# A change to a kernel

A Trainium2 kernel in Tile for eight cores. Each change is traced through the code before it is run; then its result is given, and at the end why.

## The inputs

From the reference program:

~~~python
kernel_name = 'mk_metaformer_d1_conv_nhwc512_r4_25d84a'
~~~

The reference program's inputs, by name, type and shape, before any split over the cores:

~~~text
x: bfloat16 [16, 16, 48, 128]
L0_conv_Wq: bfloat16 [128, 128]
L0_conv_Wk: bfloat16 [128, 128]
L0_conv_Wv: bfloat16 [128, 128]
L0_conv_Wo: bfloat16 [128, 128]
L0_conv_rel_pos_bias: bfloat16 [95, 8]
L0_conv_particle_rel_pos_bias: bfloat16 [31, 8]
L0_ffn_Wg: bfloat16 [128, 8]
L0_ffn_W1: bfloat16 [8, 128, 512]
L0_ffn_b1: bfloat16 [8, 512]
L0_ffn_W2: bfloat16 [8, 512, 128]
L0_ffn_b2: bfloat16 [8, 128]
~~~

## The kernel

This version passes the check below.

~~~python
import math
import concourse.bass as bass
import concourse.tile as tile
from concourse import mybir
from concourse.masks import make_identity
BF = mybir.dt.bfloat16
F32 = mybir.dt.float32
ALU = mybir.AluOpType
ACTF = mybir.ActivationFunctionType
NB = 2
T, N, C = 48, 16, 128
L = T * N
TL, TG = 6, 8
NI = 12
MASK = -1.0e30
def input_shard_spec():
    return {"x": (("core_a", "core_b", "hbm"), None, None, None)}
def kernel(tc: tile.TileContext, ins: dict, outs: list) -> None:
    nc = tc.nc
    x, out = ins["x"], outs[0]
    Wq, Wk, Wv, Wo = (ins["L0_conv_" + n] for n in ("Wq", "Wk", "Wv", "Wo"))
    rel, prel = ins["L0_conv_rel_pos_bias"], ins["L0_conv_particle_rel_pos_bias"]
    Wg, W1, b1, W2, b2 = (ins["L0_ffn_" + n] for n in ("Wg", "W1", "b1", "W2", "b2"))
    from contextlib import ExitStack
    with ExitStack() as ctx:
        const = ctx.enter_context(tc.sbuf_pool(name="const", bufs=1))
        work = ctx.enter_context(tc.sbuf_pool(name="work", bufs=2))
        ppool = ctx.enter_context(tc.sbuf_pool(name="ppool", bufs=6))
        hpool = ctx.enter_context(tc.sbuf_pool(name="hpool", bufs=4))
        ps_big = ctx.enter_context(tc.psum_pool(name="ps_big", bufs=2))
        ps_m = ctx.enter_context(tc.psum_pool(name="ps_m", bufs=1))
        m_count = [0]
        m_tags = [["m0", "m1"]]
        def m_tile(shape, dtype, name):
            m_count[0] += 1
            return ps_m.tile(shape, dtype, name=name, tag=m_tags[0][m_count[0] % len(m_tags[0])])
        halves = [True]
        def mm(out, lhsT, rhs, start=True, stop=True):
            for c0 in ((0, 64) if halves[0] else (0,)):
                c = slice(c0, c0 + 64) if halves[0] else slice(0, 128)
                nc.tensor.matmul(out[c], lhsT=lhsT[:, c], rhs=rhs, start=start, stop=stop, skip_group_check=True)
        def tp(out, in_, ident=None):
            ident = identity if ident is None else ident
            for c0 in ((0, 64) if halves[0] else (0,)):
                c = slice(c0, c0 + 64) if halves[0] else slice(0, 128)
                nc.tensor.transpose(out[c], in_[:, c], ident[:])
        ET = mybir.EngineType
        ctx.enter_context(tc.manual_schedule(engines={ET.PE, ET.Activation, ET.DVE, ET.Pool}))
        X = const.tile([128, NB, L], BF, name="X")
        def load_x(eng, b, c0=0, c1=TL * C):
            eng.dma_start(out=X[:, b, c0:c1], in_=x[b].rearrange("n (tg tl) c -> (n tg) (tl c)", tl=TL)[:, c0:c1])
        wq = const.tile([128, 128], BF, name="wq")
        wk = const.tile([128, 128], BF, name="wk")
        wv = const.tile([128, 128], BF, name="wv")
        Tt = const.tile([128, T, 8], BF, name="Tt")
        Pt = const.tile([128, N, 8], BF, name="Pt")
        ra, pa = rel[:, :], prel[:, :]
        def load_tables(eng, h0):
            eng.dma_start(out=Tt[h0 + 16:h0 + 64].rearrange("p t h -> p (t h)"),
                          in_=bass.AP(ra.tensor, ra.offset, [[8, 48], [1, 384]]))
            eng.dma_start(out=Pt[h0:h0 + 16].rearrange("p t h -> p (t h)"),
                          in_=bass.AP(pa.tensor, pa.offset, [[8, 16], [1, 128]]))
        load_x(nc.sync, 0, 0, 384)
        load_x(nc.sync, 0, 384, 768)
        eps1 = const.tile([128, 1], F32, name="eps1")
        Et = const.tile([128, T], BF, name="Et")
        En = const.tile([128, N], BF, name="En")
        maskc = const.tile([128, 4], F32, name="maskc")
        nc.vector.memset(eps1[:], 1e-6)
        for t_ in (Et, En, maskc):
            nc.vector.memset(t_[:], 1.0)
        warm = const.tile([128, 512], BF, name="warm")
        nc.vector.memset(warm[:], 0.0)
        nc.vector.memset(Tt[:], 0.0)
        nc.vector.memset(Pt[:], 0.0)
        load_tables(nc.sync, 64)
        nc.sync.dma_start(out=wk[:], in_=Wk[:, :])
        nc.sync.dma_start(out=wq[:], in_=Wq[:, :])
        nc.sync.dma_start(out=wv[:], in_=Wv[:, :])
        load_tables(nc.sync, 0)
        load_x(nc.sync, 1)
        woa = const.tile([128, 2, 128], BF, name="woa")
        wg = const.tile([128, 8], BF, name="wg")
        b2r = const.tile([128, 128], BF, name="b2r")
        w1 = const.tile([128, 8, 512], BF, name="w1")
        w1raw = const.tile([128, 8, 512], BF, name="w1raw")
        w1last = const.tile([128, 8, 512], BF, name="w1last")
        w2 = const.tile([128, 32, 128], BF, name="w2")
        w1f = w1[:].rearrange("p e f -> p (e f)")
        def late_loads():
            for a in range(4):
                nc.sync.dma_start(out=woa[32 * a:32 * a + 16, :, :],
                                  in_=Wo[:, :].rearrange("(g a e) c -> a e g c", g=2, a=4)[a])
            nc.sync.dma_start(out=wg[:], in_=Wg[:, :])
            nc.sync.dma_start(out=b2r[0:8], in_=b2[:, :])
            wl = W1[:, 127, :]
            nc.sync.dma_start(out=w1last[:], in_=bass.AP(wl.tensor, wl.offset, [[0, 128], [128 * 512, 8], [1, 512]]))
            for e in range(0, 8, 4):
                nc.sync.dma_start(out=w1raw[:, e:e + 4, :], in_=W1[e:e + 4].rearrange("e d f -> d e f"))
            for e in range(0, 8, 4):
                nc.sync.dma_start(out=w2[:, 4 * e:4 * e + 16, :],
                                  in_=W2[e:e + 4].rearrange("e (i p) d -> p (e i) d", p=128))
        mhalf = const.tile([128, 6], F32, name="mhalf")
        ebase = const.tile([128, 6], F32, name="ebase")
        sel4 = const.tile([128, 4], BF, name="sel4")
        onec = const.tile([128, 1], BF, name="onec")
        for t_ in (sel4, onec):
            nc.vector.memset(t_[:], 1.0)
        nc.vector.memset(b2r[:], 0.0)
        nc.vector.memset(mhalf[:], -0.5)
        nc.vector.memset(ebase[:], math.e)
        ident = identity = const.tile([128, 128], BF, name="ident")
        perm = const.tile([128, 128], BF, name="perm")
        def half_consts(h0):
            hs = slice(h0, h0 + 64)
            nc.gpsimd.affine_select(out=Et[hs], in_=Et[hs], pattern=[[1, T]],
                                    compare_op=ALU.is_equal, fill=0.0, base=-63, channel_multiplier=1)
            nc.gpsimd.affine_select(out=En[hs], in_=En[hs], pattern=[[1, N]],
                                    compare_op=ALU.is_equal, fill=0.0, base=-15, channel_multiplier=1)
        def head_mask(h0):
            m = maskc[h0:h0 + 64]
            nc.gpsimd.affine_select(out=m, in_=m, pattern=[[-16, 4]],
                                    compare_op=ALU.is_ge, fill=0.0, base=0, channel_multiplier=1)
            nc.gpsimd.affine_select(out=m, in_=m, pattern=[[16, 4]],
                                    compare_op=ALU.is_ge, fill=0.0, base=15, channel_multiplier=-1)
        def causal(h0):
            hs = slice(h0, h0 + 64)
            nc.gpsimd.affine_select(out=Tt[hs], in_=Tt[hs], pattern=[[-1, T], [0, 8]],
                                    compare_op=ALU.is_ge, fill=MASK, base=63, channel_multiplier=-1)
        QAt = [const.tile([128, 2, L], BF, name=f"qa{b}") for b in range(NB)]
        QA = [[QAt[b][:, g] for g in range(2)] for b in range(NB)]
        KBt = [const.tile([128, 2, 4, NI, 64], BF, name=f"kb{b}") for b in range(NB)]
        KB = [[KBt[b][:, g] for g in range(2)] for b in range(NB)]
        VB = [const.tile([128, NI, 4, 64], BF, name=f"vb{b}") for b in range(NB)]
        qrows = [slice(0, 64), slice(64, 128)]
        brows = [slice(64, 128), slice(0, 64)]
        def onehot_rows(copy, g, parts=(0, 1)):
            r = brows[g]
            o = QA[0][g][r].rearrange("p (t n) -> p t n", n=N)
            if 0 in parts:
                copy(out=o, in_=Et[r].unsqueeze(2).broadcast_to([64, T, N]))
            if 1 in parts:
                copy(out=o[0:16], in_=En[r][0:16].unsqueeze(1).broadcast_to([16, T, N]))
        def bias_rows(eng, g, i0, ni):
            r = brows[g]
            eng.tensor_tensor(
                out=KB[0][g][r, :, i0:i0 + ni, :].rearrange("p a i (tl n) -> p a (i tl) n", n=N),
                in0=Tt[r, 4 * i0:4 * (i0 + ni), 4 * g:4 * g + 4].rearrange("p t a -> p a t").unsqueeze(3).broadcast_to([64, 4, 4 * ni, N]),
                in1=Pt[r, :, 4 * g:4 * g + 4].rearrange("p n a -> p a n").unsqueeze(2).broadcast_to([64, 4, 4 * ni, N]),
                op=ALU.add)
        def vb_static(b, eng):
            for e_, i0 in zip(eng, (0, 6)):
                e_.memset(VB[b][:, i0:i0 + 6], 0.0)
        def vb_ones(b, eng):
            for a2 in range(2):
                eng.memset(VB[b][64 * a2:64 * a2 + 64, :, :, 32 * a2 + 16:32 * a2 + 17], 1.0)
        def ln_stats(src, tg, nt=TL):
            st = work.tile([128, nt, 6], F32, name="st", tag="st" + tg)
            mv = work.tile([128, nt, 2], F32, name="mv", tag="mv" + tg)
            for tl in range(nt):
                nc.vector.bn_stats(out=st[:, tl, :], in_=src[:, tl, :])
            for tl in range(nt):
                nc.vector.bn_aggr(out=mv[:, tl, :], in_=st[:, tl, :])
            return mv
        def ln_rstd(mv, eps, tg, nt=TL):
            rs = work.tile([128, nt], F32, name="rs", tag="rs" + tg)
            ve = work.tile([128, nt], F32, name="ve", tag="ve" + tg)
            nc.vector.tensor_scalar(out=ve[:], in0=mv[:, :, 1], scalar1=eps, scalar2=None, op0=ALU.add)
            nc.gpsimd.tensor_tensor(out=rs[:], in0=ve[:], in1=mhalf[:, 0:nt], op=ALU.pow)
            return rs
        def ln_apply(src, dst, mv, rs, tls=range(TL)):
            for tl in tls:
                nc.vector.tensor_scalar(out=dst[:, tl, :], in0=src[:, tl, :], scalar1=mv[:, tl, 0:1],
                                        scalar2=rs[:, tl:tl + 1], op0=ALU.subtract, op1=ALU.mult)
        def x_tok(b):
            return X[:, b, :].rearrange("p (tl c) -> p tl c", c=C)
        XT = [const.tile([128, L], BF, name=f"XT{b}") for b in range(NB)]
        kT = [const.tile([128, L], BF, name=f"kT{b}") for b in range(NB)]
        def make_xt(b, xn, after=None):
            pt = m_tile([128, TL, 128], BF, "pt")
            for tl in range(TL):
                tp(pt[:, tl, :], xn[:, tl, :], perm)
            if after is not None:
                after()
            xt_out(b, pt)
        def xt_out(b, pt):
            for h in range(2):
                nc.vector.tensor_copy(
                    XT[b][:].rearrange("c (tg tl n) -> c tl tg n", tl=TL, n=N)[:, :, 4 * h:4 * h + 4],
                    pt[:].rearrange("c tl (tg n) -> c tl tg n", n=N)[:, :, 4 * h:4 * h + 4])
        def proj(b, w, h, out=None):
            p = m_tile([128, 384], F32, "pj") if out is None else out
            mm(p, w, XT[b][:, 384 * h:384 * h + 384])
            return p
        def k_out(b, p, h, c0=0, c1=384):
            nc.vector.tensor_copy(kT[b][:, 384 * h + c0:384 * h + c1], p[:, c0:c1])
        def q_out(b, p, c0, n, g, eng):
            r = qrows[g]
            o, i = QA[b][g][r, c0:c0 + n], p[r, 0:n]
            if eng is nc.scalar:
                nc.scalar.mul(out=o, in_=i, mul=0.25)
            else:
                nc.vector.tensor_scalar(out=o, in0=i, scalar1=0.25, scalar2=None, op0=ALU.mult)
        def k_blocks(b, g, i0, ni, src=None, eng=nc.vector):
            r = qrows[g]
            for ua in range(4):
                src = kT[b] if src is None else src
                eng.tensor_scalar(out=KB[b][g][r, ua, i0:i0 + ni, :],
                                  in0=src[r, 64 * i0:64 * (i0 + ni)].rearrange("p (i k) -> p i k", k=64),
                                  scalar1=maskc[r, ua:ua + 1], scalar2=None, op0=ALU.mult)
        def v_proj(b, i0):
            pv = m_tile([128, 6, 4, 16], F32, "pv")
            for i in range(6):
                for a2 in range(2):
                    nc.tensor.matmul(pv[64 * a2:64 * a2 + 64, i], lhsT=XT[b][:, 64 * (i0 + i):64 * (i0 + i) + 64],
                                     rhs=wv[:].rearrange("c (p a e) -> c a p e", a=2, e=16)[:, a2],
                                     start=(i == 0), stop=(i == 5), skip_group_check=True)
            for a2 in range(2):
                r = slice(64 * a2, 64 * a2 + 64)
                nc.vector.tensor_copy(VB[b][r, i0:i0 + 6, :, 32 * a2:32 * a2 + 16], pv[r])
        last_exp = [None]
        NOSYNC = mybir.DependencyInfo(mybir.DependencyClass.NoSync, mybir.DependencyReason.DATA)
        pieces = []
        pos = 0
        for i in range(NI):
            for u in range(2):
                q = 64 * i
                while q < L:
                    n = min(512 - pos % 512, (512 if q < 512 else L) - q)
                    pieces.append((pos, n, i, u, q))
                    pos += n
                    q += n
        total = pos
        first_k, last_k = {}, {}
        ptiles = []
        for t0 in range(0, total, 1024):
            mine = [pc for pc in pieces if t0 <= pc[0] < t0 + 1024]
            lists = [[pc for pc in mine if pc[3] == u] for u in range(2)]
            av = []
            while any(lists):
                av += [l.pop(0) for l in lists if l]
            ptiles.append((t0, min(1024, total - t0), mine, av))
        for tile_ in ptiles:
            for pc in tile_[3]:
                key = (pc[3], pc[4] >= 512)
                first_k.setdefault(key, pc)
                last_k[key] = pc
        lo_end = max(j for j, t_ in enumerate(ptiles) for pc in t_[3] if pc[4] < 512)
        def s_step(b, g, tile_):
            t0, w, mine, _ = tile_
            S = ps_big.tile([128, 1024], F32, name="S", tag="big")
            P = ppool.tile([128, 1024], BF, name="P")
            for (p, n, i, u, q) in mine:
                for a2 in range(2):
                    rows = slice(64 * a2, 64 * a2 + 64)
                    nc.tensor.matmul(S[rows, p - t0:p - t0 + n], lhsT=KB[b][g][:, 2 * u + a2, i, :],
                                     rhs=QA[b][g][:, q:q + n], start=True, stop=True)
            last_exp[0] = nc.scalar.activation(out=P[:, :w], in_=S[:, :w], func=ACTF.Exp)
            return P
        def av_step(b, g, tile_, P, accs):
            t0, w, _, av = tile_
            for pc in av:
                p, n, i, u, q = pc
                hi = q >= 512
                q0 = q - 512 * hi
                nc.tensor.matmul(accs[hi][64 * u:64 * u + 64, q0:q0 + n], lhsT=VB[b][:, i, 2 * g + u, :],
                                     rhs=P[:, p - t0:p - t0 + n], start=first_k[(u, hi)] is pc,
                                     stop=last_k[(u, hi)] is pc, skip_group_check=True)
        YSt = [const.tile([128, 2, L], BF, name=f"ys{b}") for b in range(NB)]
        YS = [[YSt[b][:, g] for g in range(2)] for b in range(NB)]
        def attention_stream(order, stages, ps_acc):
            slots = [(b, g, j) for (b, g) in order for j in range(len(ptiles))]
            accs = {}
            pend = []
            def flush():
                b, g, j, P = pend.pop(0)
                if j == 0:
                    accs[(b, g)] = [ps_acc.tile([128, 512], F32, name="accL", tag="accL")[:],
                                    ps_acc.tile([128, 256], F32, name="accH", tag="accH")[:]]
                a = accs[(b, g)]
                av_step(b, g, ptiles[j], P, a)
                if j == lo_end:
                    nc.vector.tensor_copy(YS[b][g][:, 0:512], a[0])
                if j == len(ptiles) - 1:
                    nc.vector.tensor_copy(YS[b][g][:, 512:768], a[1])
            for k, (b, g, j) in enumerate(slots):
                P = s_step(b, g, ptiles[j])
                pend.append((b, g, j, P))
                while len(pend) > (2 if k > 5 else 3) and not (pend[0][2] == 0 and len(pend) == 3 and k > 5):
                    flush()
                for f in stages.get(k, ()):
                    f()
            while pend:
                flush()
        flag = const.tile([1, NB], mybir.dt.int32, name="flag")
        okc = const.tile([128, NB], F32, name="okc")
        okb = const.tile([128, NB], BF, name="okb")
        SAFE = float(48 * 128)
        def check(b, lt):
            lf = lt[:].rearrange("p g j a -> p (g j a)")
            ge = work.tile([128, 48], F32, name="ge")
            nc.vector.tensor_scalar(out=ge[:], in0=lf, scalar1=1e-25, scalar2=None, op0=ALU.is_ge)
            ok = work.tile([128, 48], F32, name="ok")
            nc.vector.scalar_tensor_tensor(out=ok[:], in0=lf, scalar=1e30, in1=ge[:],
                                           op0=ALU.is_le, op1=ALU.mult, accum_out=okc[:, b:b + 1])
            nc.vector.tensor_copy(okb[:, b:b + 1], okc[:, b:b + 1])
        def count_bad(b):
            pc = m_tile([64, 1], F32, "pc")
            nc.tensor.matmul(pc[:], lhsT=okb[:, b:b + 1].broadcast_to([128, 64]), rhs=onec[:], start=True, stop=True)
            nc.vector.tensor_scalar(out=flag[:, b:b + 1], in0=pc[0:1], scalar1=-1.0, scalar2=SAFE, op0=ALU.mult, op1=ALU.add)
        selh = const.tile([4, 4, 64], BF, name="selh")
        def make_selh():
            nc.gpsimd.memset(selh[:], 1.0)
            nc.gpsimd.affine_select(out=selh[:], in_=selh[:], pattern=[[-1, 4], [0, 64]], compare_op=ALU.is_equal,
                                    fill=0.0, base=0, channel_multiplier=1)
        def attention_with_max(b, s_tile, acc_tile):
            kg = w1raw[:, 0:6, :].rearrange("p e f -> p (e f)").rearrange("p (a i k) -> p a i k", a=4, i=NI)
            vg = w1last[:, 0:3, :].rearrange("p e f -> p (e f)").rearrange("p (i g k) -> p i g k", i=NI, g=1)
            qg = w1last[:, 3:5, :].rearrange("p e f -> p (e f)")[:, 0:L].unsqueeze(1)
            with tc.For_i(0, 2, 1) as g:
                nc.vector.tensor_copy(qg, QAt[b][:, bass.ds(g, 1), :])
                nc.vector.tensor_copy(kg.rearrange("p a i k -> p (a i k)").unsqueeze(1),
                                      KBt[b][:].rearrange("p g a i k -> p g (a i k)")[:, bass.ds(g, 1), :])
                nc.vector.tensor_copy(vg, VB[b][:].rearrange("p i (g u) k -> p i g (u k)", u=2)[:, :, bass.ds(g, 1), :])
                mx = const.tile([128, 6, 4], F32, name="mx", tag="mx")
                nc.vector.memset(mx[:], -3.0e38)
                with tc.For_i(0, NI, 1) as i:
                    for j in range(6):
                        sp = s_tile([128, 4, 64], F32, "sp")
                        nc.tensor.matmul(sp[:], lhsT=qg[:, 0, 128 * j:128 * j + 128],
                                         rhs=kg[:, :, bass.ds(i, 1), :].rearrange("p a i k -> p a (i k)"),
                                         start=True, stop=True)
                        m1 = work.tile([128, 4], F32, name="m1")
                        nc.vector.tensor_reduce(out=m1[:], in_=sp[:], axis=mybir.AxisListType.X, op=ALU.max)
                        nc.vector.tensor_tensor(out=mx[:, j, :], in0=mx[:, j, :], in1=m1[:], op=ALU.max)
                nm = work.tile([128, 6, 4], BF, name="nm")
                nc.vector.tensor_scalar(out=nm[:], in0=mx[:], scalar1=-1.0, scalar2=None, op0=ALU.mult)
                pn = s_tile([4, L], BF, "pn")
                for j in range(6):
                    nc.tensor.transpose(pn[:, 128 * j:128 * j + 128], nm[:, j, :], ident[:])
                nmt = const.tile([4, L], BF, name="nmt", tag="nmt")
                nc.vector.tensor_copy(nmt[:], pn[:])
                ya = const.tile([128, L], F32, name="ya", tag="ya")
                nc.vector.memset(ya[:], 0.0)
                with tc.For_i(0, NI, 1) as i:
                    kbi = work.tile([128, 4, 64], BF, name="kbi")
                    nc.vector.tensor_copy(kbi[:], kg[:, :, bass.ds(i, 1), :].rearrange("p a i k -> p a (i k)"))
                    vbi = work.tile([128, 128], BF, name="vbi")
                    nc.vector.tensor_copy(vbi[:], vg[:, bass.ds(i, 1), 0, :].rearrange("p i k -> p (i k)"))
                    for q0 in (0, 384):
                        acc = acc_tile([128, 512], F32, "gacc")
                        for u in range(2):
                            S = s_tile([128, 512], F32, "fS")
                            P = work.tile([128, 384], BF, name="fP")
                            SS = work.tile([128, 384], F32, name="fSS")
                            nc.tensor.matmul(S[:, 0:384], lhsT=kbi[:, 2 * u:2 * u + 2, :].rearrange("p a k -> p (a k)"),
                                             rhs=qg[:, 0, q0:q0 + 384], start=True, stop=False)
                            nc.tensor.matmul(S[:, 0:384], lhsT=selh[:, 2 * u:2 * u + 2, :].rearrange("p a k -> p (a k)"),
                                             rhs=nmt[:, q0:q0 + 384], start=False, stop=True)
                            nc.vector.tensor_copy(SS[:], S[:, 0:384])
                            nc.scalar.activation(out=P[:], in_=SS[:], func=ACTF.Exp)
                            nc.tensor.matmul(acc[64 * u:64 * u + 64, 0:384], lhsT=vbi[:, 64 * u:64 * u + 64],
                                             rhs=P[:], start=True, stop=True, skip_group_check=True)
                        nc.vector.tensor_tensor(out=ya[:, q0:q0 + 384], in0=ya[:, q0:q0 + 384], in1=acc[:, 0:384], op=ALU.add)
                nc.vector.tensor_copy(YSt[b][:, bass.ds(g, 1), :].rearrange("p g l -> p (g l)"), ya[:])
        X1B = const.tile([128, NB, TL, C], F32, name="X1B")
        b2b = const.tile([128, 128], F32, name="b2b")
        two = const.tile([128, 128], BF, name="two")
        def b2_sum():
            pb2 = m_tile([128, 128], F32, "pb2")
            mm(pb2, two, b2r[:])
            nc.vector.tensor_copy(b2b[:], pb2[:])
        def fold_w1(e):
            nc.gpsimd.tensor_tensor(out=w1[:, e, :], in0=w1raw[:, e, :], in1=w1last[:, e, :], op=ALU.subtract)
            if e == 7:
                nc.sync.dma_start(out=w1[127:128], in_=b1[:, :].unsqueeze(0))
        tiles = [(b, tl) for b in range(NB) for tl in range(TL)]
        sizes = [4, 4, 2, 1, 1]
        chunks = [tiles[sum(sizes[:k]):sum(sizes[:k + 1])] for k in range(len(sizes))]
        XA = [const.tile([128, C], F32, name=f"xa{h}") for h in range(2)]
        WT = [const.tile([128, 2, n, 128], BF, name=f"wt{c}") for c, n in enumerate(sizes)]
        RXs = [const.tile([128, 2, 6, 4, 32], BF, name=f"rx{b}") for b in range(NB)]
        Rs = {}
        def normalizers(b, s_tile=m_tile):
            lt = s_tile([128, 2, 6, 4], F32, "lt")
            for g in range(2):
                for j in range(6):
                    mm(lt[:, g, j, :], YS[b][g][:, 128 * j:128 * j + 128], sel4[:])
            check(b, lt)
            R = work.tile([128, 2, 6, 4], BF, name="R")
            with nc.allow_low_precision("softmax normalizer in bf16"):
                nc.vector.reciprocal(out=R[:], in_=lt[:])
            Rs[b] = R
        def spread(b):
            for g in range(2):
                nc.vector.tensor_copy(RXs[b][:, g], Rs[b][:, g].unsqueeze(3).broadcast_to([128, 6, 4, 32]))
        def fallback(b, s_tile, acc_tile):
            bad = nc.values_load(flag[0:1, b:b + 1], min_val=0, max_val=int(SAFE))
            with tc.If(bad > 0, preferred_fallthrough_block=False):
                was, halves[0] = halves[0], False
                attention_with_max(b, s_tile, acc_tile)
                normalizers(b, s_tile)
                spread(b)
                halves[0] = was
                if b == 1:
                    nc.scalar.activation(out=junk[:, 1:2], in_=eps1[:], func=ACTF.Gelu)
        onesr = const.tile([1, 1024], BF, name="onesr")
        def ones_rows():
            for c, n in enumerate(sizes):
                nc.sync.dma_start(out=WT[c][127:128].rearrange("p k j t -> p (k j t)"), in_=onesr[:, 0:256 * n])
        YN = [[const.tile([128, L], BF, name=f"yn{b}{g}") for g in range(2)] for b in range(NB)]
        def post_norm(b, waits):
            waits = iter(waits)
            for g in range(2):
                for j0 in (0, 3):
                    rb = m_tile([128, 384], F32, "rb")
                    for j in range(3):
                        mm(rb[:, 128 * j:128 * j + 128], RXs[b][:, g, j0 + j].rearrange("p a e -> p (a e)"), ident[:])
                    cs = slice(128 * j0, 128 * j0 + 384)
                    hv = lambda ap: ap.rearrange("p (tg tl n) -> p tg tl n", tl=TL, n=N)
                    nc.vector.tensor_tensor(
                        out=YN[b][g][:].rearrange("p (tl n tg) -> p tg tl n", tl=TL, n=N)[:, 4 * (j0 // 3):4 * (j0 // 3) + 4],
                        in0=hv(YS[b][g][:, cs]), in1=hv(rb[:]), op=ALU.mult)
                    yield next(waits)
        def post_tiles(b, tl0, nt, on_act):
            X1 = work.tile([128, nt, C], F32, name="X1")
            for t0 in range(0, nt, 2):
                po = m_tile([128, 2, C], F32, "po")
                for j in range(2):
                    for g in range(2):
                        mm(po[:, j, :], YN[b][g][:, 128 * (tl0 + t0 + j):128 * (tl0 + t0 + j) + 128], woa[:, g, :],
                           start=g == 0, stop=g == 1)
                nc.vector.tensor_tensor(out=X1[:, t0:t0 + 2, :],
                                        in0=X[:, b, :].rearrange("p (tl c) -> p tl c", c=C)[:, tl0 + t0:tl0 + t0 + 2, :],
                                        in1=po[:], op=ALU.add)
                if t0 + 2 < nt:
                    yield 1
            mv = ln_stats(X1, "b", nt)
            rs = ln_rstd(mv, 1e-5, "b", nt)
            nc.gpsimd.tensor_tensor(out=X1B[:, b, tl0:tl0 + nt], in0=X1[:],
                                    in1=b2b[:].unsqueeze(1).broadcast_to([128, nt, C]), op=ALU.add)
            yield 3
            xn2 = work.tile([128, nt, C], BF, name="xn2")
            ln_apply(X1, xn2, mv, rs, range(nt))
            yield 2 if nt > 2 else 1
            pt = m_tile([128, nt, 128], BF, "pt2")
            for j in range(nt):
                tp(pt[:, j, :], xn2[:, j, :])
            XT2 = work.tile([128, nt, 128], BF, name="XT2")
            nc.vector.tensor_copy(XT2[:], pt[:])
            yield 1
            pg = m_tile([128, nt, 8], F32, "pg")
            for j in range(nt):
                mm(pg[:, j, :], XT2[:, j, :], wg[:])
            m8 = work.tile([128, nt, 8], F32, name="m8")
            for j in range(nt):
                nc.vector.max(out=m8[:, j, :], in_=pg[:, j, :])
            d = work.tile([128, nt], F32, name="d")
            nc.vector.tensor_tensor(out=d[:], in0=m8[:, :, 1], in1=m8[:, :, 0], op=ALU.subtract)
            e = work.tile([128, nt], F32, name="e")
            if on_act:
                nc.scalar.activation(out=e[:], in_=d[:], func=ACTF.Exp)
            else:
                nc.gpsimd.tensor_tensor(out=e[:], in0=ebase[:, 0:nt], in1=d[:], op=ALU.pow)
                yield 2
            pp = work.tile([128, nt], F32, name="pp")
            nc.vector.tensor_scalar(out=d[:], in0=e[:], scalar1=1.0, scalar2=None, op0=ALU.add)
            nc.vector.reciprocal(out=pp[:], in_=d[:])
            wx = work.tile([128, nt, C], BF, name="wx")
            for j in range(nt):
                nc.vector.tensor_scalar(out=wx[:, j, :], in0=xn2[:, j, :], scalar1=pp[:, j:j + 1], scalar2=None, op0=ALU.mult)
            yield 2 if nt > 2 else 1
            pw = m_tile([128, nt, 128], BF, "pw")
            for j in range(nt):
                tp(pw[:, j, :], wx[:, j, :])
            last2 = (b, tl0) == (1, 4)
            if last2:
                for h in range(2):
                    q = slice(64 * h, 64 * h + 64)
                    w0, w1_ = (WT[3 + h][0:127, k, 0, :].rearrange("p (t q) -> p t q", t=2) for k in range(2))
                    nc.vector.tensor_copy(w0, pw[0:127, :, q])
                    nc.vector.tensor_tensor(out=w1_, in0=XT2[0:127, :, q], in1=w0, op=ALU.subtract)
                    for t in range(2):
                        nc.gpsimd.tensor_copy(XA[h][64 * t:64 * t + 64], X1B[q, b, 4 + t, :])
            for c, ch in enumerate(chunks):
                js = [j for j, (bb, tl) in enumerate(ch) if bb == b and tl0 <= tl < tl0 + nt]
                if js and not last2:
                    j, n, o = js[0], len(js), ch[js[0]][1] - tl0
                    nc.vector.tensor_copy(WT[c][0:127, 0, j:j + n, :], pw[0:127, o:o + n, :])
                    nc.vector.tensor_tensor(out=WT[c][0:127, 1, j:j + n, :], in0=XT2[0:127, o:o + n, :],
                                            in1=WT[c][0:127, 0, j:j + n, :], op=ALU.subtract)
            yield 1
        def chain(*gens):
            for g_ in gens:
                yield from g_
        def stepper(gen):
            wait = [0]
            def step():
                if wait[0] > 0:
                    wait[0] -= 1
                if wait[0] == 0:
                    wait[0] = next(gen, 10 ** 9)
            return step
        def out_chunk(c, acc):
            ch, nt = chunks[c], sizes[c]
            if c >= 3:
                return out_half(c - 3, acc)
            runs = []
            for j, (b, tl) in enumerate(ch):
                if runs and runs[-1][1] == b:
                    runs[-1][3] += 1
                else:
                    runs.append([j, b, tl, 1])
            O = const.tile([128, nt, C], BF, name=f"O{c}")
            for j, b, tl, n in runs:
                nc.vector.tensor_tensor(out=O[:, j:j + n, :], in0=acc[:, j:j + n, :],
                                        in1=X1B[:, b, tl:tl + n, :], op=ALU.add)
            every = const.tile([128, 8, nt, C], BF, name=f"every{c}")
            ev = every[:].rearrange("p r j c -> p r (j c)")
            with tc.collective(replica_groups=[list(range(8))], shared_outs=[every[:]], sems=1) as cc:
                (recv,) = cc.sems
                cc.remote_dma_broadcast_einops(ev, O[:].rearrange("p j c -> p (j c)"), remote_sem=recv, repeat="R p f -> S p R f")
                cc.wait_inc(recv, 16, acquire=[every[:]])
            for j, b, tl, n in runs:
                ov = out[:, :, :, :].rearrange("(r b) n (tg tl) c -> b (n tg) r tl c", b=2, tl=TL)[b]
                nc.sync.dma_start(out=ov[:, :, tl:tl + n, :].rearrange("p r tl c -> p r (tl c)"),
                                  in_=every[:, :, j:j + n, :].rearrange("p r j c -> p r (j c)"))
        def out_half(h, acc):
            O = const.tile([128, C], BF, name=f"Oh{h}")
            nc.vector.tensor_tensor(out=O[:], in0=acc[:, 0, :], in1=XA[h][:], op=ALU.add)
            every = const.tile([64, 8, 2, C], BF, name=f"everyh{h}")
            ev = every[:].rearrange("p r t c -> p r (t c)")
            with tc.collective(replica_groups=[list(range(8))], shared_outs=[every[:]], sems=1) as cc:
                (recv,) = cc.sems
                cc.remote_dma_broadcast_einops(ev, O[:], remote_sem=recv, repeat="R (t p) f -> S p R (t f)", sizes={"t": 2})
                cc.wait_inc(recv, 16, acquire=[every[:]])
            ov = out[:, :, :, :].rearrange("(r b) n (tg tl) c -> b (n tg) r tl c", b=2, tl=TL)[1]
            nc.sync.dma_start(out=ov[64 * h:64 * h + 64, :, 4:6, :].rearrange("p r tl c -> p r (tl c)"), in_=ev)
        K_CHECK = 13
        LAG = 4
        def ffn_stream(pre_check, guard, stages, ps_g):
            units = []
            for c, nt in enumerate(sizes):
                steps = [4 // nt] * (8 * nt)
                if c == len(sizes) - 1:
                    steps[-1:] = [2, 1, 1]
                h0 = 0
                for nh in steps:
                    units.append((c, h0, nh))
                    h0 += nh
            accs = {}
            Hs, HSs = {}, {}
            def front(k, slot):
                c, h0, nh = units[k]
                nt = sizes[c]
                pool, tag = (ps_g, "g") if slot % 3 == 2 else (ps_big, "big")
                G = pool.tile([128, nh, 2, nt * 128], F32, name="G", tag=tag)
                wv_ = WT[c][:].rearrange("p k j t -> p (k j t)")
                for h in range(nh):
                    gv = G[:, h].rearrange("p k t -> p (k t)")
                    for q in range(0, 256 * nt, 512):
                        q1 = min(q + 512, 256 * nt)
                        nc.tensor.matmul(gv[:, q:q1], lhsT=w1f[:, 128 * (h0 + h):128 * (h0 + h) + 128],
                                         rhs=wv_[:, q:q1], start=True, stop=True, skip_group_check=True)
                return nc.scalar.activation(out=Hs[k][:], in_=G[:], func=ACTF.Gelu)
            def middle(k):
                if k == len(units) - 1:
                    return
                nc.vector.tensor_tensor(out=HSs[k][:], in0=Hs[k][:, :, 0, :], in1=Hs[k][:, :, 1, :], op=ALU.add)
            def back(k):
                c, h0, nh = units[k]
                nt = sizes[c]
                for h in range(nh):
                    for j in range(nt):
                        ht = h0 + h
                        cs = slice(128 * j, 128 * j + 128)
                        terms = [Hs[k][:, h, 0, cs], Hs[k][:, h, 1, cs]] if k == len(units) - 1 else [HSs[k][:, h, cs]]
                        for i, t in enumerate(terms):
                            nc.tensor.matmul(accs[c][:, j, :], lhsT=t, rhs=w2[:, ht, :], start=(ht == 0 and j == 0),
                                             stop=(ht == 31 and j == nt - 1 and i == len(terms) - 1), skip_group_check=True)
            def tile_h(k):
                c, h0, nh = units[k]
                return hpool.tile([128, nh, 2, sizes[c] * 128], BF, name="H", tag="H")
            def tile_hs(k):
                c, h0, nh = units[k]
                return hpool.tile([128, nh, sizes[c] * 128], BF, name="HS", tag="HS")
            n = len(units)
            for k in range(n + LAG):
                if k < n:
                    Hs[k] = tile_h(k)
                    gi = front(k, k)
                    if k == 0:
                        tc.add_manual_dep(gi.ins, last_exp[0].ins.name, NOSYNC, reason="one table switch")
                if 0 <= k - 2 < n:
                    HSs[k - 2] = tile_hs(k - 2)
                    middle(k - 2)
                if 0 <= k - LAG < n:
                    c, h0, nh = units[k - LAG]
                    if h0 == 0:
                        accs[c] = ps_m.tile([128, sizes[c], 128], F32, name="facc", tag="m1" if c in (0, 1, 3) else "m0")
                    back(k - LAG)
                    if h0 + nh == 32:
                        out_chunk(c, accs[c])
                if k < len(pre_check):
                    pre_check[k]()
                if k == K_CHECK:
                    guard()
                for k0, step in stages:
                    if k >= k0:
                        step()
        junk = work.tile([128, 2], F32, name="junk")
        nc.scalar.activation(out=junk[:, 0:1], in_=eps1[:], func=ACTF.Sqrt)
        half_consts(64)
        half_consts(0)
        head_mask(0)
        nc.gpsimd.memset(perm[:], 1.0)
        nc.gpsimd.affine_select(out=perm[:].rearrange("p (tg n) -> p tg n", n=N), in_=perm[:].rearrange("p (tg n) -> p tg n", n=N),
                                pattern=[[-1, TG], [-8, N]], compare_op=ALU.is_equal, fill=0.0, base=0, channel_multiplier=1)
        vb_static(0, (nc.vector, nc.gpsimd))
        causal(64)
        bias_rows(nc.gpsimd, 0, 0, 4)
        att = tc.psum_pool(name="ps_acc", bufs=1)
        ps_acc = att.__enter__()
        fill_ps = ps_big.tile([128, 256], F32, name="fill", tag="big")
        def warm_up(k, n=256):
            for _ in range(k):
                nc.tensor.matmul(fill_ps[:, 0:n], lhsT=warm[:, 0:128], rhs=warm[:, 0:n], start=True, stop=True)
        warm_up(76, 72)
        onehot_rows(nc.scalar.copy, 0)
        onehot_rows(nc.vector.tensor_copy, 1, (0,))
        xn0 = work.tile([128, TL, C], BF, name="xn", tag="xn")
        sd0 = work.tile([128, TL], F32, name="sd0")
        rs0 = work.tile([128, TL], F32, name="rs0")
        nm0 = work.tile([128, 2], F32, name="nm0")
        mv0 = []
        for h in range(2):
            hs = slice(3 * h, 3 * h + 3)
            mv0.append(ln_stats(x_tok(0)[:, hs], f"0{h}", 3))
            nc.scalar.activation(out=sd0[:, hs], in_=mv0[h][:, :, 1], func=ACTF.Sqrt, bias=eps1[:, 0:1])
        for h in range(2):
            hs = slice(3 * h, 3 * h + 3)
            last = 3 * h + 2
            nc.vector.reciprocal(out=rs0[:, hs], in_=sd0[:, hs])
            nc.vector.scalar_tensor_tensor(out=nm0[:, h:h + 1], in0=mv0[h][:, 2, 0:1], scalar=-1.0,
                                           in1=rs0[:, last:last + 1], op0=ALU.mult, op1=ALU.mult)
            for tl in (3 * h, 3 * h + 1):
                nc.vector.tensor_scalar(out=xn0[:, tl, :], in0=x_tok(0)[:, tl, :], scalar1=mv0[h][:, tl - 3 * h, 0:1],
                                        scalar2=rs0[:, tl:tl + 1], op0=ALU.subtract, op1=ALU.mult)
            nc.scalar.activation(out=xn0[:, last, :], in_=x_tok(0)[:, last, :], func=ACTF.Identity,
                                 scale=rs0[:, last:last + 1], bias=nm0[:, h:h + 1])
        nc.scalar.activation(out=junk[:, 1:2], in_=eps1[:], func=ACTF.Exp)
        onehot_rows(nc.vector.tensor_copy, 1, (1,))
        vb_ones(0, nc.vector)
        make_xt(0, xn0, after=lambda: warm_up(1))
        pq0 = ps_acc.tile([128, 384], F32, name="pq0", tag="accL")
        pq1 = ps_acc.tile([128, 384], F32, name="pq1", tag="accH")
        proj(0, wq, 0, out=pq0)
        pk0 = proj(0, wk, 0)
        proj(0, wq, 1, out=pq1)
        pk1 = proj(0, wk, 1)
        warm_up(2)
        k_blocks(0, 0, 0, 2, src=pk0)
        q_out(0, pq0, 0, 384, 0, nc.scalar)
        q_out(0, pq1, 384, 384, 0, nc.scalar)
        q_out(0, pq1, 384, 384, 1, nc.scalar)
        k_out(0, pk0, 0)
        bias_rows(nc.gpsimd, 0, 4, 3)
        bias_rows(nc.gpsimd, 0, 7, 3)
        bias_rows(nc.gpsimd, 0, 10, 2)
        head_mask(64)
        causal(0)
        for i0 in (6, 9):
            bias_rows(nc.gpsimd, 1, i0, 3)
        nc.gpsimd.memset(woa[:], 0.0)
        late_loads()
        def static_b1():
            for g in range(2):
                nc.sync.dma_start(out=QA[1][g][brows[g]], in_=QA[0][g][brows[g]])
                nc.sync.dma_start(out=KB[1][g][brows[g]], in_=KB[0][g][brows[g]])
        def pool_consts():
            nc.gpsimd.memset(ident[:], 1.0)
            nc.gpsimd.affine_select(out=ident[:], in_=ident[:], pattern=[[-1, 128]], compare_op=ALU.is_equal,
                                    fill=0.0, base=0, channel_multiplier=1)
            nc.gpsimd.affine_select(out=sel4[:], in_=sel4[:], pattern=[[-32, 4]],
                                    compare_op=ALU.is_equal, fill=0.0, base=-16, channel_multiplier=1)
            nc.gpsimd.memset(two[:], 2.0)
            nc.gpsimd.memset(onesr[:], 1.0)
            make_selh()
        st = {}
        def b1_xn(tls):
            if "xn" not in st:
                st["xn"] = work.tile([128, TL, C], BF, name="xn", tag="xn")
            ln_apply(x_tok(1), st["xn"], st["mv"], st["rs"], tls)
        def b1_xt(h):
            if h == 0:
                st["pt"] = m_tile([128, TL, 128], BF, "pt")
            for tl in range(3 * h, 3 * h + 3):
                tp(st["pt"][:, tl, :], st["xn"][:, tl, :], perm)
            if h == 1:
                xt_out(1, st["pt"])
        def b1_stats():
            mv = ln_stats(x_tok(1), "a")
            st.update(mv=mv, rs=ln_rstd(mv, 1e-6, "a"))
        def b1_q(h):
            p = proj(1, wq, h)
            for g in range(2):
                q_out(1, p, 384 * h, 384, g, nc.vector)
        step0 = stepper(chain(post_norm(0, (1, 1, 1, 2)), post_tiles(0, 0, 4, True)))
        slots = {
            0: [lambda: k_blocks(0, 0, 2, 4), lambda: q_out(0, pq0, 0, 384, 1, nc.vector)],
            1: [lambda: v_proj(0, 0)],
            2: [lambda: k_out(0, pk1, 1), lambda: k_blocks(0, 0, 6, 6)],
            3: [lambda: v_proj(0, 6)],
            4: [lambda: bias_rows(nc.vector, 1, 0, 3), lambda: k_blocks(0, 1, 0, 3)],
            5: [b1_stats, pool_consts, lambda: (vb_static(1, (nc.gpsimd, nc.gpsimd)), vb_ones(1, nc.gpsimd))],
            6: [lambda: bias_rows(nc.vector, 1, 3, 3), lambda: k_blocks(0, 1, 3, 3)],
            8: [lambda: b1_xn(range(0, 3))],
            9: [lambda: b1_xn(range(3, 6))],
            11: [lambda: b1_xt(0)],
            12: [lambda: b1_xt(1), lambda: k_blocks(0, 1, 6, 6), static_b1, ones_rows],
            13: [lambda: k_out(1, proj(1, wk, 0), 0), lambda: k_blocks(1, 0, 0, 6)],
            14: [lambda: k_out(1, proj(1, wk, 1), 1), lambda: k_blocks(1, 0, 6, 6, eng=nc.gpsimd)],
            15: [lambda: b1_q(0)],
            16: [lambda: b1_q(1)],
            18: [lambda: v_proj(1, 0)],
            19: [lambda: v_proj(1, 6)],
            20: [b2_sum],
        }
        for e in range(8):
            slots.setdefault(20 + e, []).append(lambda e=e: fold_w1(e))
        slots.setdefault(22, []).append(lambda: normalizers(0))
        slots.setdefault(23, []).extend([lambda: count_bad(0), lambda: spread(0)])
        def tagged(pool, tag):
            return lambda shape, dtype, name: pool.tile(shape, dtype, name=name, tag=tag)
        slots.setdefault(24, []).append(lambda: fallback(0, tagged(ps_m, "m1"), tagged(ps_m, "m0")))
        for k in range(25, 40):
            slots.setdefault(k, []).append(step0)
        slots[27].append(lambda: k_blocks(1, 1, 0, 6))
        slots[28].append(lambda: k_blocks(1, 1, 6, 6))
        attention_stream([(0, 0), (0, 1), (1, 0), (1, 1)], slots, ps_acc)
        att.__exit__(None, None, None)
        for _ in range(12):
            step0()
        halves[0] = False
        m_tags[0] = ["m0"]
        ps_g = ctx.enter_context(tc.psum_pool(name="ps_g", bufs=1))
        step1 = stepper(chain(post_norm(1, (1, 1, 1, 1)), *[post_tiles(1, t0, 2, False) for t0 in (0, 2, 4)]))
        ffn_stream([lambda: None] * 9 + [lambda: normalizers(1), lambda: None, lambda: None, lambda: (count_bad(1), spread(1))],
                   lambda: fallback(1, tagged(ps_m, "m0"), tagged(ps_g, "g")), [(3, stepper(post_tiles(0, 4, 2, False))), (K_CHECK + 1, step1)], ps_g)
~~~

## The check

Each version is built for the chip and then run in the instruction-level simulator with its race detector on. The run must end, and the outputs must be finite and agree with the reference within bounds. A version can fail by a data race, a semaphore race, a deadlock, NaN or inf, wrong values, a read of memory that it has not written, or a refusal by the build. The simulator fills memory that was never written with NaN and refuses most reads of bytes that still belong to an earlier tile. Tile gives a tile its slot at its first write; tiles of one tag take their slots in the order in which the code first writes them, while other ready work may be reordered; a deadlock over slots is found when the kernel is built.

## Change 1, to the kernel above

~~~diff
--- before.py
+++ after.py
@@ -26,9 +26,11 @@
         const = ctx.enter_context(tc.sbuf_pool(name="const", bufs=1))
         work = ctx.enter_context(tc.sbuf_pool(name="work", bufs=2))
         ppool = ctx.enter_context(tc.sbuf_pool(name="ppool", bufs=6))
-        hpool = ctx.enter_context(tc.sbuf_pool(name="hpool", bufs=4))
-        ps_big = ctx.enter_context(tc.psum_pool(name="ps_big", bufs=2))
+        hpool = ctx.enter_context(tc.sbuf_pool(name="hpool", bufs=3))
+        spool = ctx.enter_context(tc.sbuf_pool(name="spool", bufs=4))
         ps_m = ctx.enter_context(tc.psum_pool(name="ps_m", bufs=1))
+        big = tc.psum_pool(name="ps_big", bufs=2)
+        ps_big = big.__enter__()
         m_count = [0]
         m_tags = [["m0", "m1"]]
         def m_tile(shape, dtype, name):
@@ -375,7 +377,7 @@
             if e == 7:
                 nc.sync.dma_start(out=w1[127:128], in_=b1[:, :].unsqueeze(0))
         tiles = [(b, tl) for b in range(NB) for tl in range(TL)]
-        sizes = [4, 4, 2, 1, 1]
+        sizes = [3, 3, 3, 1, 1, 1]
         chunks = [tiles[sum(sizes[:k]):sum(sizes[:k + 1])] for k in range(len(sizes))]
         XA = [const.tile([128, C], F32, name=f"xa{h}") for h in range(2)]
         WT = [const.tile([128, 2, n, 128], BF, name=f"wt{c}") for c, n in enumerate(sizes)]
@@ -439,7 +441,7 @@
             rs = ln_rstd(mv, 1e-5, "b", nt)
             nc.gpsimd.tensor_tensor(out=X1B[:, b, tl0:tl0 + nt], in0=X1[:],
                                     in1=b2b[:].unsqueeze(1).broadcast_to([128, nt, C]), op=ALU.add)
-            yield 3
+            yield 3 if on_act else 2
             xn2 = work.tile([128, nt, C], BF, name="xn2")
             ln_apply(X1, xn2, mv, rs, range(nt))
             yield 2 if nt > 2 else 1
@@ -477,7 +479,7 @@
             if last2:
                 for h in range(2):
                     q = slice(64 * h, 64 * h + 64)
-                    w0, w1_ = (WT[3 + h][0:127, k, 0, :].rearrange("p (t q) -> p t q", t=2) for k in range(2))
+                    w0, w1_ = (WT[4 + h][0:127, k, 0, :].rearrange("p (t q) -> p t q", t=2) for k in range(2))
                     nc.vector.tensor_copy(w0, pw[0:127, :, q])
                     nc.vector.tensor_tensor(out=w1_, in0=XT2[0:127, :, q], in1=w0, op=ALU.subtract)
                     for t in range(2):
@@ -503,8 +505,8 @@
             return step
         def out_chunk(c, acc):
             ch, nt = chunks[c], sizes[c]
-            if c >= 3:
-                return out_half(c - 3, acc)
+            if c >= 4:
+                return out_half(c - 4, acc)
             runs = []
             for j, (b, tl) in enumerate(ch):
                 if runs and runs[-1][1] == b:
@@ -536,71 +538,60 @@
                 cc.wait_inc(recv, 16, acquire=[every[:]])
             ov = out[:, :, :, :].rearrange("(r b) n (tg tl) c -> b (n tg) r tl c", b=2, tl=TL)[1]
             nc.sync.dma_start(out=ov[64 * h:64 * h + 64, :, 4:6, :].rearrange("p r tl c -> p r (tl c)"), in_=ev)
-        K_CHECK = 13
-        LAG = 4
-        def ffn_stream(pre_check, guard, stages, ps_g):
+        K_CHECK = 10
+        LAG = 3
+        def ffn_stream(pre_check, guard, stages, pools):
             units = []
-            for c, nt in enumerate(sizes):
-                steps = [4 // nt] * (8 * nt)
-                if c == len(sizes) - 1:
-                    steps[-1:] = [2, 1, 1]
-                h0 = 0
-                for nh in steps:
-                    units.append((c, h0, nh))
-                    h0 += nh
+            for cs, counts in (((0, 1, 2), [1, 1, 1] + [2] * 46 + [1]), ((3, 4, 5), [6] * 15 + [3, 2, 1])):
+                segs = [(c, h) for c in cs for h in range(32)]
+                assert sum(counts) == len(segs)
+                for n in counts:
+                    units.append(segs[:n])
+                    segs = segs[n:]
+            n = len(units)
             accs = {}
             Hs, HSs = {}, {}
-            def front(k, slot):
-                c, h0, nh = units[k]
-                nt = sizes[c]
-                pool, tag = (ps_g, "g") if slot % 3 == 2 else (ps_big, "big")
-                G = pool.tile([128, nh, 2, nt * 128], F32, name="G", tag=tag)
-                wv_ = WT[c][:].rearrange("p k j t -> p (k j t)")
-                for h in range(nh):
-                    gv = G[:, h].rearrange("p k t -> p (k t)")
-                    for q in range(0, 256 * nt, 512):
-                        q1 = min(q + 512, 256 * nt)
-                        nc.tensor.matmul(gv[:, q:q1], lhsT=w1f[:, 128 * (h0 + h):128 * (h0 + h) + 128],
-                                         rhs=wv_[:, q:q1], start=True, stop=True, skip_group_check=True)
+            def front(k):
+                nt = sizes[units[k][0][0]]
+                w = 256 * nt
+                G = pools(k)([128, len(units[k]), 2, nt * 128], F32, "G")
+                gv = G[:].rearrange("p h k t -> p (h k t)")
+                for i, (c, h) in enumerate(units[k]):
+                    wv_ = WT[c][:].rearrange("p k j t -> p (k j t)")
+                    q = w * i
+                    while q < w * (i + 1):
+                        q1 = min(512 * (q // 512 + 1), w * (i + 1))
+                        nc.tensor.matmul(gv[:, q:q1], lhsT=w1f[:, 128 * h:128 * h + 128],
+                                         rhs=wv_[:, q - w * i:q1 - w * i], start=True, stop=True, skip_group_check=True)
+                        q = q1
                 return nc.scalar.activation(out=Hs[k][:], in_=G[:], func=ACTF.Gelu)
             def middle(k):
-                if k == len(units) - 1:
-                    return
-                nc.vector.tensor_tensor(out=HSs[k][:], in0=Hs[k][:, :, 0, :], in1=Hs[k][:, :, 1, :], op=ALU.add)
+                if k < n - 1:
+                    nc.vector.tensor_tensor(out=HSs[k][:], in0=Hs[k][:, :, 0, :], in1=Hs[k][:, :, 1, :], op=ALU.add)
             def back(k):
-                c, h0, nh = units[k]
-                nt = sizes[c]
-                for h in range(nh):
+                for s_, (c, h) in enumerate(units[k]):
+                    nt = sizes[c]
+                    if h == 0:
+                        accs[c] = ps_m.tile([128, nt, 128], F32, name="facc", tag="m1" if c in (0, 1, 2, 4) else "m0")
                     for j in range(nt):
-                        ht = h0 + h
                         cs = slice(128 * j, 128 * j + 128)
-                        terms = [Hs[k][:, h, 0, cs], Hs[k][:, h, 1, cs]] if k == len(units) - 1 else [HSs[k][:, h, cs]]
+                        terms = [Hs[k][:, s_, 0, cs], Hs[k][:, s_, 1, cs]] if k == n - 1 else [HSs[k][:, s_, cs]]
                         for i, t in enumerate(terms):
-                            nc.tensor.matmul(accs[c][:, j, :], lhsT=t, rhs=w2[:, ht, :], start=(ht == 0 and j == 0),
-                                             stop=(ht == 31 and j == nt - 1 and i == len(terms) - 1), skip_group_check=True)
-            def tile_h(k):
-                c, h0, nh = units[k]
-                return hpool.tile([128, nh, 2, sizes[c] * 128], BF, name="H", tag="H")
-            def tile_hs(k):
-                c, h0, nh = units[k]
-                return hpool.tile([128, nh, sizes[c] * 128], BF, name="HS", tag="HS")
-            n = len(units)
+                            nc.tensor.matmul(accs[c][:, j, :], lhsT=t, rhs=w2[:, h, :], start=(h == 0 and j == 0),
+                                             stop=(h == 31 and j == nt - 1 and i == len(terms) - 1), skip_group_check=True)
+                    if h == 31:
+                        out_chunk(c, accs[c])
             for k in range(n + LAG):
                 if k < n:
-                    Hs[k] = tile_h(k)
-                    gi = front(k, k)
+                    Hs[k] = hpool.tile([128, len(units[k]), 2, sizes[units[k][0][0]] * 128], BF, name="H", tag="H")
+                    gi = front(k)
                     if k == 0:
                         tc.add_manual_dep(gi.ins, last_exp[0].ins.name, NOSYNC, reason="one table switch")
                 if 0 <= k - 2 < n:
-                    HSs[k - 2] = tile_hs(k - 2)
+                    HSs[k - 2] = spool.tile([128, len(units[k - 2]), sizes[units[k - 2][0][0]] * 128], BF, name="HS", tag="HS")
                     middle(k - 2)
                 if 0 <= k - LAG < n:
-                    c, h0, nh = units[k - LAG]
-                    if h0 == 0:
-                        accs[c] = ps_m.tile([128, sizes[c], 128], F32, name="facc", tag="m1" if c in (0, 1, 3) else "m0")
                     back(k - LAG)
-                    if h0 + nh == 32:
-                        out_chunk(c, accs[c])
                 if k < len(pre_check):
                     pre_check[k]()
                 if k == K_CHECK:
@@ -743,7 +734,18 @@
             step0()
         halves[0] = False
         m_tags[0] = ["m0"]
-        ps_g = ctx.enter_context(tc.psum_pool(name="ps_g", bufs=1))
+        gpools = [tc.psum_pool(name="ps_g", bufs=1)]
+        ps_g = gpools[0].__enter__()
+        ps_6 = []
+        def g_tile(k):
+            if k < 3:
+                return tagged(ps_g, "g") if k == 2 else tagged(ps_big, "big")
+            if not ps_6:
+                gpools[0].__exit__(None, None, None)
+                big.__exit__(None, None, None)
+                ps_6.append(ctx.enter_context(tc.psum_pool(name="ps_6", bufs=2)))
+            return tagged(ps_6[0], "g6")
         step1 = stepper(chain(post_norm(1, (1, 1, 1, 1)), *[post_tiles(1, t0, 2, False) for t0 in (0, 2, 4)]))
-        ffn_stream([lambda: None] * 9 + [lambda: normalizers(1), lambda: None, lambda: None, lambda: (count_bad(1), spread(1))],
-                   lambda: fallback(1, tagged(ps_m, "m0"), tagged(ps_g, "g")), [(3, stepper(post_tiles(0, 4, 2, False))), (K_CHECK + 1, step1)], ps_g)
+        ffn_stream([lambda: None] * 7 + [lambda: normalizers(1), lambda: None, lambda: (count_bad(1), spread(1))],
+                   lambda: fallback(1, tagged(ps_m, "m0"), g_tile(K_CHECK)),
+                   [(3, stepper(post_tiles(0, 4, 2, False))), (K_CHECK + 1, step1)], g_tile)
~~~

### Trace

1. The diff, hunk by hunk.
- Pools: `hpool` bufs 4→3; new `spool` bufs=4; `ps_m` is now entered before `ps_big`, and `ps_big` is opened by hand.
- `sizes` becomes [3,3,3,1,1,1]; this alters `chunks`, `WT`, `O`, `every` and `ones_rows`.
- `post_tiles`: one yield is 2 when not `on_act`. The `last2` case writes `WT[4+h]`.
- `out_chunk`: halves start at c=4.
- `ffn_stream`: `K_CHECK` 10, `LAG` 3, units are lists of (c,h), G comes from `pools(k)`, and `facc` tags are m1 for 0,1,2,4 and m0 for 3,5.
- Tail: `g_tile` closes `ps_g` and `big` at k=3 and opens `ps_6` with 2 buffers; the pre_check list is shorter.

2. Does SBUF still fit? H was 4·2048 and HS 4·1024, 12288 in all. H is now 2·2·384·2 = 3072 (also 6·2·128·2), times 3 = 9216; HS is 1536·4 = 6144; together 15360, so growth is 3072. The total is needed.
 - Const through `Pt`: 4864. Small constants and `warm`: 1216. `woa`, `wg`, `b2r`: 800. Four FFN weight tiles: 32768. `mhalf` to `perm`: 640. Subtotal 40288.
 - QA 6144, KB 24576, VB 12288, XT and kT 6144, YS 6144: 95584.
 - Flags and `selh` 608, `mx`, `nmt`, `ya` 4704, X1B 6144, `b2b`, `two`, XA 1792: 108832.
 - WT 12·512 = 6144, RXs 6144, `onesr` 2048, YN 6144: 129312.
 - O is 10·256 and `every` 10·2048 (ten tiles before and after): 152352. Halves 512+8192: 161056.
 - `ppool` 12288. `work` is about 11392·2 = 22784. Sum 196128.
 - With 15360 it is 211488. The Trainium skill puts the usable space at about 208 KiB, 212992. It fits by about 1.5 KiB; tight, and small rounding is the only doubt.

3. PSUM banks. `ps_m` holds m0 and m1, one bank each (facc is 3·128·4 = 1536 bytes). `big` is 2·2 banks, and `accL`/`accH` fill the other two until `att.__exit__`. G for k=0,1,2 is 768 fp32, 3072 bytes, two banks: big, big, g; total 8. At k=3 `gpools[0].__exit__` precedes `big.__exit__`, last in first out, and `ps_6` takes 2·3 banks: 2·2·384·4 = 6144 bytes, and 6·2·128·4 = 6144. Total 8 again. Could a closed pool still be asked for a tile? `g_tile(k)` returns `ps_6` for every k≥3, and the guard's `g_tile(K_CHECK)` runs at k=10. No other use of `ps_big` follows.

4. Are banks handed over while in use? G(0), G(1), G(2) are each read by one Gelu emitted in `front` before k=3. G(3)'s matmul must follow those reads; Tile tracks it, and the Gelus precede it in order, so no cycle arises.

5. Unit counts. 3+92+1 = 96 and 90+6 = 96, so both asserts hold; units are 50+18 = 68. `for n in counts` uses n, but `n = len(units)` is set afterwards, before the closures run. Groups share one nt, so `sizes[units[k][0][0]]` is right for every seg.

6. Bank splits in `front`. w=768: seg 0 writes 0–512 and 512–768; seg 1 writes 768–1024 and 1024–1536, with rhs 0:256 and 256:768. Each lies in one bank. Bank 1 gets two `start=True` matmuls on disjoint columns. Does the second destroy the first? The Trainium skill's PSUM page says that `first_mm` clears bits, not data, and neither accumulates further. For w=256, pairs share a bank likewise. Gelu reads three banks in shape [2,2,384] or [6,2,128], equal to H.

7. Is each WT written before its read in program order? Chunk 0 is (0,0..2); chunk 1 is (0,3..5); chunk 2 is (1,0..2); chunk 3 is (1,3).
 - `post_tiles(0,0,4)` gives c=0 n=3 o=0 and c=1 j=0 o=3. It is finished within the attention slots and the 12 extra steps.
 - `post_tiles(0,4,2)` steps at k=3,5,6,7,9,10 and writes WT[1][1:3] at k=10. Seg 32 is in unit 17.
 - step1 from k=11: post_norm at 11–14, then 15,17,18,19,21,22 writes WT[2][0:2]. 23,25,26,27,29,30 writes WT[2][2] (o=0) and WT[3][0] (o=1). Seg 64 is in unit 33.
 - 31 to 38 writes WT[4], WT[5]; units 50 and later read them.
 Row 127 comes from `ones_rows`, 256·n elements, at most 768 of 1024. All are in order.

8. H and HS rotation. H(k) takes H(k-3)'s slot; its reader `middle(k-3)` is issued at iteration k-1. HS(k) takes HS(k-4)'s slot; HS(k-2), allocated at iteration k, replaces HS(k-6), read by `back(k-6)` at k-3. `back(k-3)` at k reads HS written at k-1. The last unit reads H(67) directly, and nothing reuses it. No wait points forward.

9. facc chain. Unit 17 is (0,31),(1,0): `back` finishes c=0, calls `out_chunk(0)`, then takes m1 for c=1, so the read comes before the next first write. Unit 33 does the same for c=2. In the second group c=3 uses m0 and c=4 m1 after c=2 is read; c=5 takes m0 after `out_chunk(3)`. m0's last `m_tile` is at k=38, long before `back(50)` at k=53. `start` is only at h=0, j=0; the later columns find clear bits and overwrite, one open group per bank.

10. m0 before that: `normalizers(1)` at k=7, `count_bad` at 9, fallback at 10 and post steps. Every `m_tile` is consumed before its yield, so no tile is held across another's write. `flag` is written at 9 and loaded at 10.

11. Fallback with g6: `gacc` is one bank in a three-bank slot. G(10)'s Gelu is emitted before the guard, and the slots free without later work. s_tile m0 is disjoint from the live facc in m1. The branch's scratch in `w1raw` follows `fold_w1` (slots 20–27).

12. Outputs. c=0..3 give single runs with tl 0,3,0,3; c=4,5 go to `out_half(0)`, `out_half(1)` with `XA` written at k=38. Every tile 0..11 is stored once. There are six collectives instead of five, each with its own `every` and semaphore and each sending before its wait; every core issues them in one order. Pool work queued behind a wait needs no remote partner that waits on it. How many collective semaphores the builder has is not shown.

13. Weighing: indices, banks, slot orders and write-before-read all close. The riskiest access is G(3) in `ps_6` over the banks of `big` and `ps_g`, closed by both `__exit__` calls after the Gelus that read them. The remaining doubts are the 1.5 KiB SBUF margin and closing a pool by hand inside the manual schedule. A pass is forecast.

Verdict before the run: it passes the check (chance of passing: 82 in 100).

### Result

The version passed the check.

## Why change 1 passed

A near version deadlocked:

~~~text
concourse.bass_interp.DeadlockException: Deadlock detected!
Tile pw_2600 (needed by I-2601, InstMatmult from kernel.py::48) is waiting for a slot of tag 'm0' of pool 'ps_m' (bufs=1); all of that tag's slots are held by facc_2560.
If the tiles on a line above must be live at the same time, raise bufs= for their tag or give some of them another tag.
Core 0, ins I-2602, InstMatmult from kernel.py::48 deadlocked waiting for instruction I-2601, InstMatmult from kernel.py::48 to start in instruction I-2602
Core 0, ins I-2603, InstTensorCopy from kernel.py::483 deadlocked waiting for instruction I-2602, InstMatmult from kernel.py::48 to complete in instruction I-2603
[cut]
~~~

From that version to this one:

~~~diff
--- before.py
+++ after.py
@@ -573,5 +573,5 @@
                     nt = sizes[c]
                     if h == 0:
-                        accs[c] = ps_m.tile([128, nt, 128], F32, name="facc", tag="m1" if c in (0, 1, 3, 5) else "m0")
+                        accs[c] = ps_m.tile([128, nt, 128], F32, name="facc", tag="m1" if c in (0, 1, 2, 4) else "m0")
                     for j in range(nt):
                         cs = slice(128 * j, 128 * j + 128)
~~~

The easiest place to break is the one-buffer tag `m0`. After `m_tags[0] = ["m0"]`, every later `m_tile` uses it.

`step1` starts at k=11 and makes its last `pw` at k=38. Accumulator c=2 starts in unit 33, so `back(33)` first writes it at k=36, and it is released only after `out_chunk(2)`, which follows unit 49 at k=52. The passing line, `tag="m1" if c in (0, 1, 2, 4) else "m0"`, puts c=2 in m1. The first accumulator in m0 is then c=3, first written by `back(50)` at k=53, after the last `pw`.

The near version's tuple `(0, 1, 3, 5)` sent c=2 to m0. Its message says pw_2600 waits for m0, held by facc_2560. The copy that waits behind it, kernel.py::483, is `nc.vector.tensor_copy(w0, pw[0:127, :, q])` in the `last2` branch, so this is the `pw` of k=38, and c=2 is the only accumulator begun in m0 by then. The accumulator's remaining matmuls are written after those transposes on TensorE, whose order is manual, so the slot could not come free (the printed message does not show that half of the cycle).

The rule comes from the message and the code: with bufs=1, a tile held across another first write of its tag must not need work queued behind that write.

On a chip. No chip run of this version is shown, and a pass in the simulator leaves that open.

The trace in hindsight. The forecast was right. Step 9 decided it: "m0's last `m_tile` is at k=38, long before `back(50)` at k=53". Both numbers recount.

Step 7: "units 50 and later read them" is false for `WT[4]` and `WT[5]`; units 50 to 54 read only `WT[3]`, and the first reads are in units 55 and 60. Step 12: "Pool work queued behind a wait" is false of `cc.wait_inc` itself here: without block_collective this marker executes nothing and itself holds no engine.

Step 13 named G(3) as the riskiest access; the near run points to the m0 tag instead. The result settles that SBUF fits, that the hand-closed pools build, and that there are semaphores for six collectives; how many the builder has in all, which step 12 left open, it does not show.

To carry over. When regrouping moves long-lived accumulators among one-buffer tags, compare each accumulator's first write and release with the last short-lived tile of the same tag, counted in loop trips.
